# A change to a kernel

A Trainium2 kernel in raw Bass for eight cores. Each change is traced through the code before it is run; then its result is given, and at the end why.

## The inputs

From the reference program:

~~~python
kernel_name = 'mk_seq_postln_d2_jaxref_1024_09e852'
~~~

The reference program's inputs, by name, type and shape, before any split over the cores:

~~~text
L0_attn_x: float32 [8, 2048, 1024]
L0_attn_wq: float32 [1024, 256]
L0_attn_bq: float32 [256]
L0_attn_wqc: float32 [256, 896]
L0_attn_bqc: float32 [896]
L0_attn_wqr: float32 [1024, 128]
L0_attn_bqr: float32 [128]
L0_attn_wkv: float32 [1024, 256]
L0_attn_bkv: float32 [256]
L0_attn_wkr: float32 [1024, 128]
L0_attn_bkr: float32 [128]
L0_attn_wkc: float32 [256, 896]
L0_attn_bkc: float32 [896]
L0_attn_wv: float32 [256, 1024]
L0_attn_bv: float32 [1024]
L0_attn_wo: float32 [1024, 1024]
L0_attn_bo: float32 [1024]
L0_ffn_Wg: float32 [1024, 32]
L0_ffn_W1: float32 [32, 1024, 512]
L0_ffn_W2: float32 [32, 512, 1024]
L0_ffn_W3: float32 [32, 1024, 512]
L0_ffn_Ws1: float32 [1024, 1024]
L0_ffn_Ws2: float32 [1024, 1024]
L0_ffn_Ws3: float32 [1024, 1024]
L1_attn_wq: float32 [64, 1024]
L1_attn_wk: float32 [64, 1024]
L1_attn_wv: float32 [64, 1024]
L1_attn_wo: float32 [1024, 64]
L1_ffn_w_gate: int32 [3072, 1024]
L1_ffn_w_up: int32 [3072, 1024]
L1_ffn_w_down: int32 [1024, 3072]
~~~

## The kernel

This version passes the check below. Parts that the changes do not touch are left out, as marked.

~~~python
import math
import numpy as np
import ml_dtypes
import concourse.bass as bass
import concourse.mybir as mybir
from concourse.bass import IndirectOffsetOnAxis
from concourse.bass_utils import run_bass_kernel_spmd
F32 = mybir.dt.float32
BF16 = mybir.dt.bfloat16
I32 = mybir.dt.int32
U32 = mybir.dt.uint32
U8 = mybir.dt.uint8
# ... lines 13 to 15 left out
S = 2048
# ... lines 17 to 27 left out
for _c, _dd in UNITS:
    FIRST.append(FIRST[-1] + 4 * (_c + 1))
NSTEP = FIRST[-1]
STEP = []
for _u, (_c, _dd) in enumerate(UNITS):
    for _kb in range(4 * (_c + 1)):
        STEP.append((_u, _c, _dd, _kb))
MASKED = [0]
for _u, _c, _dd, _kb in STEP:
    MASKED.append(MASKED[-1] + (_kb >= 4 * _c))
# ... lines 38 to 40 left out
for _p in range(NSTEP // 2):
    SUMMED.append(SUMMED[-1] + (_p not in PAIR_LAST))
# ... lines 43 to 46 left out
AFTER = {q: p for p, q in enumerate(BEFORE) if q is not None}
# ... lines 48 to 51 left out
HSLOT = {u: i % 2 for i, u in enumerate(SWI)}
BANK = {"b0": 0, "b1": 1, "b2": 2, "b3": 3, "b4": 4, "b5": 5, "f6": 6, "f7": 7,
# ... lines 54 to 61 left out
def loads(p):
    if source(p)[0] in ("sh", "direct"):
        return [("wd", p, i) for i in range(6)]
    return [("wl", p)]
# ... lines 66 to 73 left out
def outproj_items(tt):
    out = []
    for hf in range(2):
        out += [([("op", tt, hf, i)], i == 3) for i in range(4)]
        out[-1][0].append(("oe", tt, hf))
# ... lines 79 to 84 left out
def norm_one(c):
# ... lines 86 to 88 left out
    for i in range(3):
        op[tc][i][0].append(("L1", ta, i))
        rt[ta][2 * i][0].append(("L1", tc, i))
    op[tc][5][0].append(("L2", ta))
    op[tc][6][0].append(("L3", ta))
    op[td][2][0].append(("L2", tb))
    op[td][4][0].append(("L3", tb))
    for late, tt in ((tb, tc), (tc, td)):
        rt[late][4][0].append(("L2", tt))
        rt[late][5][0].append(("L3", tt))
    if c:
        op[tb][0][0].insert(0, ("R2", c - 1))
        op[tb][4][0].insert(0, ("R3", c - 1))
        op[tb][6][0].append(("pl", 8 * c - 8))
        op[tb][7][0].append(("pl", 8 * c - 7))
        op[tb] = op[tb][:4] + [([("RX", c - 1), ("pf", c - 1)], True)] + op[tb][4:] + slot_table(c - 1)
    out = op[ta] + op[tb] + op[tc] + op[td] + rt[ta] + rt[tb] + rt[tc] + rt[td]
    if c == 2:
        out += [([("R2", c)], True), ([], True), ([], True), ([("RX", c), ("pf", c)], True), ([], True)]
        out += [([("R3", c)], True), ([], True), ([("pl", 8 * c), ("pl", 8 * c + 1)], True)] + slot_table(c)
    return out
def slot_table(c):
    out = [([("hot", 8 * c + i)] + ([("pl", 8 * c + i + 2)] if i < 6 else []), False) for i in range(7)]
    return out + [([("hot", 8 * c + 7), ("tb", c)], True)]
PACE = 0.9
def attention_steps(seq):
# ... lines 115 to 135 stand in the diff
    for c in range(NCH):
        e = FIRST[8 * c + 8]
        put(e + 2, ("SE", c), ("EV", 8 * c + 7))
        if c < 3:
            for i in range(4):
                put(e + 3 + (i if c else i // 2), ("RQ", c, i))
            put(e + (7 if c else 5), ("HL", c))
    queue, held, spread, credit = [], False, [], 0.0
    for g in range(NSTEP + 3):
        if g < NSTEP:
            seq.append(("S", g))
        if g >= 3:
            seq.append(("X", g - 3))
            if g % 2 == 0:
                seq.append(("SM", (g - 4) // 2))
        seq += fixed.get(g, [])
        for c in range(3):
            if g == FIRST[8 * c + 8] + (10 if c else 8):
                spread = [("BC", c, dd) for dd in range(8)]
        credit = min(credit + PACE, 2.0)
        if spread and not held:
            it = spread.pop(0)
            seq += [it, ("NO",) + it[1:]]
            if not spread:
                queue += norm_one(it[1])
        elif queue and (credit >= 1.0 or spread):
# ... lines 162 to 167 left out
def tail_steps(seq):
    def flat(slots):
        return [it for items, closed in slots for it in items]
    def gu(c, m):
        return [("gu", SH0, c, m)]
    def up(c, m):
        return [("up", SH0, c, m)]
    def dn(c, m):
        return [("dn", SH0, c, 2 * m), ("dn", SH0, c, 2 * m + 1)]
    def rows(tt):
        return [("tp", tt, 0, 0), ("tp", tt, 0, 1), ("te", tt, 0), ("tp", tt, 1, 0), ("tp", tt, 1, 1), ("te", tt, 1),
                ("xt", tt)]
    def logits(tt):
        return [("rt", tt, 0), ("rt", tt, 1), ("rl", tt)]
    def fold(tt):
        return [("rm", tt), ("re", tt)]
    seq += [("lt", c) for c in range(3)]
    seq += [("RQ", 3, i) for i in range(4)] + [("HL", 3)] + gu(0, 0) + gu(0, 1)
    for dd in range(8):
        seq += [("BC", 3, dd), ("NO", 3, dd)]
        if dd % 2:
            seq += [("ly3", 12 + dd // 2)]
        if dd == 4:
            seq += up(0, 0)
    seq += up(0, 1) + gu(0, 2) + [("cast", 14)] + loads(1)
# ... lines 193 to 199 stand in the diff
    seq += [("R2", 3)] + gu(2, 0) + [("RX", 3), ("pf", 3)] + up(2, 0) + gu(2, 1) + [("R3", 3)]
    seq += [("pl", 24), ("pl", 25)] + up(2, 1) + gu(2, 2)
    for j in range(24, 32):
        seq += [("hot", j)] + ([("pl", j + 2)] if j < 30 else [])
        if j == 25:
            seq += up(2, 2) + gu(2, 3)
        if j == 27:
            seq += up(2, 3) + dn(1, 1)
        if j == 29:
            seq += dn(1, 2) + dn(1, 3)
# ... lines 210 to 216 stand in the diff
def expert_steps(seq):
    late = loads(AFTER[0])
    for e in range(EXP):
        for m in range(4):
            seq.append(("eg", e, m))
            if e and m < 3:
                seq += [("ed", e - 1, 2 * m), ("ed", e - 1, 2 * m + 1), ("sc", 3 * (e - 1) + m)]
            if e + 1 < EXP and m < 3:
                b = 3 * (e + 1) + m
                seq.append(("tr", b))
                if b + NXG < NBLK:
                    seq.append(("gt", b + NXG))
            if e and m == 2:
                late += loads(AFTER[e]) if e in AFTER and AFTER[e] < FF0 else []
                if e == 27:
                    seq += [("lx2", c) for c in range(3)]
            take = 1 + m % 2
            seq += late[:take]
            late = late[take:]
    return late
def combine_steps(seq, late):
    for c in range(NCH):
        for m in range(4):
            seq.append(("gu", SH1, c, m))
            if c == 0:
# ... lines 242 to 245 left out
            else:
# ... lines 247 to 249 left out
                if (c, m) == (1, 1):
                    seq += late + loads(AFTER[31])
                if (c, m) == (2, 0):
                    seq += loads(AFTER[32])
    for tt in range(12, 16):
        combine_tile(seq, tt)
    seq += loads(AFTER[SH1])
    seq += [("Q", 0), ("M2b", 15), ("t2", 14), ("kv", 13), ("kv", 14), ("t2", 15), ("Q", 1), ("My", 15),
            ("kv", 15), ("en",), ("Q", 2), ("LM", 0), ("LM", 1), ("Q", 3)]
def combine_tile(seq, tt):
    for hf in range(2):
        seq.append(("dc", tt, hf))
    if tt + NYR < 16:
        seq.append(("yl", tt + NYR))
    seq.append(("M2a", tt))
    if tt >= 1:
        seq.append(("M2b", tt - 1))
    if tt >= 2:
        seq.append(("t2", tt - 2))
    if tt >= 3:
        seq.append(("kv", tt - 3))
def last_steps(seq):
# ... lines 272 to 275 left out
    for tt in range(4):
# ... lines 277 to 280 left out
    for i, (p, c) in enumerate(FFN_UNITS):
        for m in range(4):
            seq.append(("gu", p, c, m))
            tt = 4 * c + 4 + m
            if p == FF0 and c < 3:
                if m >= 2:
                    seq.append(("t3", tt - 2))
                seq += out(tt)
                if m:
                    seq.append(("N2b", tt - 1))
            if p == FF0 + 1 and c < 3:
                seq += [[("N2b", 4 * c + 7), ("t3", 4 * c + 6)], [("t3", 4 * c + 7)], [], []][m]
            if i:
                q, b = FFN_UNITS[i - 1]
                seq += [("dn", q, b, 2 * m), ("dn", q, b, 2 * m + 1)]
                if q == NPASS - 1:
                    seq.append(("Za", 4 * b + m))
                    if 4 * b + m:
                        seq.append(("Zb", 4 * b + m - 1))
                if m == 3 and b == 3 and q in AFTER:
                    seq += loads(AFTER[q])
    for t in range(4):
        seq += [("dn", NPASS - 1, 3, 2 * t), ("dn", NPASS - 1, 3, 2 * t + 1), ("Za", 12 + t), ("Zb", 11 + t)]
    seq.append(("Zb", 15))
def build_sequence():
    seq = []
    for c in range(NCH):
        seq += [("A", c, m) for m in (4, 5)] + [("RP", c, nm) for nm in "qk"] \
            + [("A", c, m) for m in range(4)] + [("G7", c)] + ([("B", c - 2)] if c >= 2 else [])
        if c + 2 < NCH:
# ... lines 311 to 325 stand in the diff
    combine_steps(seq, late)
    last_steps(seq)
    return seq
SEQ = build_sequence()
class SelfSem:
    def __init__(self, eng, handle):
        self.eng = eng
        self.handle = handle
        self.n = 0
    def mark(self, instr):
        self.n += 1
        return instr.then_inc(self.handle, 1)
    def wait(self):
        self.eng.wait_ge(self.handle, self.n)
class Kern:
    def __init__(self):
        nc = bass.Bass("TRN2", target_bir_lowering=False, dynamic_dma_scratch_size=8192)
        self.nc = nc
        self.sems = {}
        self.filled = {}
        self.taken = {}
        self.done = {}
        d = {}
        def din(name, shape, dt=F32):
            d[name] = nc.dram_tensor(name, shape, dt, kind="ExternalInput").ap()
        def dmid(name, shape, dt):
# ... lines 352 to 374 left out
        def sb(name, shape, dt):
            return nc.alloc_sbuf_tensor(name, shape, dt).ap()
        self.psum = nc.alloc_psum_tensor("psum", [128, 4096], F32).ap()
        self.bA = sb("bA_s", [128, 6], F32)
        self.bqc = sb("bqc_s", [128, 7], F32)
        self.bkc = sb("bkc_s", [128, 7], F32)
        self.tri = sb("tri_s", [128, 128], BF16)
        self.upper = sb("upper_s", [128, 128], BF16)
        self.identb = sb("identb_s", [128, 128], BF16)
        self.identf = sb("identf_s", [128, 128], F32)
        self.normsel = sb("normsel_s", [128, 64], BF16)
        self.sumsel = sb("sumsel_s", [128, 60], BF16)
        self.pairsel = sb("pairsel_s", [128, 64], BF16)
        self.diagsel = sb("diagsel_s", [128, 8], F32)
        self.iota = sb("iota_s", [128, 128], F32)
        self.number = sb("number_s", [128, 64], F32)
        self.wg = sb("wg_s", [128, 256], F32)
        self.foldsel = sb("foldsel_s", [128, 32], F32)
        self.negmb = sb("negmb", [128, 32], F32)
        self.nr = sb("nr", [128, 8], F32)
        self.diag = sb("diag", [128, 8], F32)
        self.mhalf = sb("mhalf", [128, 1], F32)
        self.st = sb("st", [128, 4 * 24], F32)
        self.lgc = sb("lgc", [128, 128], F32)
        self.m8 = sb("m8", [128, 32], F32)
        self.ix8 = sb("ix8", [128, 32], U32)
        self.ixf = sb("ixf", [128, 16], F32)
        self.t4 = sb("t4", [128, 16], F32)
        self.se = sb("se", [128, 4], F32)
        self.pos = sb("pos", [128, 16], F32)
        self.jj = sb("jj", [128, 16], F32)
        self.lane = sb("lane", [128, 16], F32)
        self.blk = sb("blk", [128, 16], F32)
# ... lines 408 to 414 stand in the diff
        return self.scr[:, off:off + elems * size].bitcast(dt)
    def memory(self):
        f = lambda off, n: self.at(off, n, F32)
        h = lambda off, n: self.at(off, n, BF16)
        self.y = f(0, 16 * 1024).rearrange("p (t d) -> p t d", t=16)
        self.wA = h(0, 6 * 1024).rearrange("p (m k n) -> p m k n", m=6, k=8)
        self.wc = {"k": h(12288, 1792).rearrange("p (k n) -> p k n", k=2),
# ... lines 422 to 429 stand in the diff
        self.k = h(98304, 32 * 512).rearrange("p (c d n) -> p c d n", c=4, d=8)
        self.v = h(131072, 128 * 128).rearrange("p (t d n) -> p t d n", t=16, d=8)
        self.wo = h(163840, 8192).rearrange("p (k n) -> p k n", k=8)
        self.sq = h(163840, 16 * 512).rearrange("p (i n) -> p i n", i=16)
        self.cos = [f(180224 + 4096 * i, 512) for i in range(2)]
        self.sin = [f(182272 + 4096 * i, 512) for i in range(2)]
        self.rot = {"q": f(188416, 512), "k": f(190464, 512)}
        self.rope = {"q": f(192512, 512), "k": f(194560, 512)}
        self.E = [h(180224 + 2048 * i, 1024).rearrange("p (i n) -> p i n", i=2) for i in range(NE)]
        self.xb = [h(o, 1024) for o in (190464, 206848)]
        self.hot = [f(190464 + 1024 * i, 256).rearrange("p (s n) -> p s n", s=2) for i in range(2)]
        self.val = [f(192512 + 1536 * i, 384).rearrange("p (s w b) -> p s w b", s=2, w=2) for i in range(2)]
        self.xtf = [f(o, 1024).rearrange("p (k n) -> p k n", k=8) for o in (192512, 90112)]
        self.sub = f(192512, 128)
        self.oh = h(193024, 512)
        self.tmp = f(194048, 512)
        self.xtb = [h(o, 1024).rearrange("p (k n) -> p k n", k=8) for o in (196608, 208896)]
        self.bo_f = f(196608, 1024)[64:65, :]
        self.biassel = h(203776, 128)[64:128, :]
        self.lgt = f(198656, 128)
        self.mtot = f(199168, 32)
        self.bo2 = h(200704, 1024)[64:128, :]
        self.ones = f(202752, 128)
        self.rec = f(203776, 512)[0:64, :]
        self.hl = h(205824, 512)
        self.xT = h(98304, 16 * 1024).rearrange("p (t k n) -> p t k n", t=16, k=8)
# ... lines 456 to 473 left out
        self.kv = h(94208, 2048).rearrange("p (t n) -> p t n", t=16)
# ... lines 475 to 480 left out
    def bank(self, slot, n=1):
        b = BANK[slot]
        return self.psum[:, b * 512:(b + n) * 512]
    def take(self, slot, key):
        n = self.taken.get(slot, 0)
        self.taken[slot] = n + 1
        self.filled[key] = (slot, n + 1)
        return n, self["free_" + slot], self["full_" + slot]
    def use(self, key):
        slot, n = self.filled[key]
        return self["full_" + slot], n, self["free_" + slot], slot
    def stats(self, tt):
        return self.st[:, (tt % 4) * 24:(tt % 4) * 24 + 24]
def pass_end(p):
    if SH0 < p < SH1:
        return ("ed", p - 1, 5)
    return ("dc", 15, 1) if p == SH1 else ("dn", p, 3, 7)
def fslot(i):
    return "f6" if i % 2 == 0 else "f7"
def xtf(K, tt):
    return K.xtf[tt % 2 if tt >= 12 else 0]
def filler(tt, i):
    return "f7" if tt < 12 else fslot(i)
def wait_pass(K, eng, p):
    if BEFORE[p] is not None:
        full, n, free, slot = K.use(pass_end(BEFORE[p]))
        eng.wait_ge(full, n)
    elif p == 1:
        eng.wait_ge(K["ctx"], NSTEP)
    elif p == 2:
        eng.wait_ge(K["ctx"], NSTEP)
        full, n, free, slot = K.use(("op", 15, 1))
        eng.wait_ge(full, n)
    elif p == 3:
# ... lines 515 to 526 stand in the diff
    for k in range(8):
        if order == 0 and k % 4 == 0:
            t.wait_ge(K["xt%d_%d" % (c % 2, k // 4)], 16 * (c // 2 + 1))
        mm = t.matmul(K.bank(slot), K.wA[:, m, k, :], x[:, k, :], start=(k == 0), stop=(k == 7))
    mm.then_inc(full, 1)
def pe_value(K, t, c, j):
    tt, hf = j // 2, j % 2
    if c == 0 and j == 0:
        t.wait_ge(K["wv"], 16)
# ... lines 536 to 547 stand in the diff
    nm, m = ("k", i) if i < 7 else ("q", i - 7)
    if c == 0 and i == 0:
# ... lines 550 to 563 stand in the diff
    mm.then_inc(full, 1)
def pe_norms(K, t, c, w, h):
    slot = "f7" if c == 3 else fslot(w)
    if h == 0:
        n, free, full = K.take(slot, ("N", c, w))
        if c == 0 and w == 0:
            t.wait_ge(K["const"], 16 * 14)
        if n:
            t.wait_ge(free, n)
    t.wait_ge(K["sq" + "qk"[w]], 8 * c + 4 * h + 4)
    for j in range(4):
        mm = t.matmul(K.bank(slot)[32 * j:32 * j + 32, :], K.normsel[:, 32 * h:32 * h + 32],
                      K.sq[:, 8 * w + 4 * h + j, :], start=(h == 0), stop=(h == 1))
    if h == 1:
        mm.then_inc(K["full_" + slot], 1)
def pe_bound(K, t, c):
    n, free, full = K.take("f7", ("B", c))
    t.wait_ge(free, n)
    t.wait_ge(K["diag"], c + 1)
# ... lines 583 to 591 stand in the diff
    j = max(kb - 4 * c, 0)
    ps = K.psum[:, (g % 2) * 1024:(g % 2 + 1) * 1024].rearrange("p (i n) -> p i n", i=2)
    for i in range(2):
        po = 64 * i
        mm = t.matmul(ps[:, i, 128 * j:512],
                      K.k[po:po + 64, kb // 4, dd, (kb % 4) * 128:(kb % 4 + 1) * 128],
                      K.q[po:po + 64, c, dd, 128 * j:512], start=True, stop=True)
    mm.then_inc(K["score"], 1)
def pe_context(K, t, g):
    u, c, dd, kb = STEP[g]
    nkb = 4 * (c + 1)
    if kb >= 4 * c:
# ... lines 604 to 611 stand in the diff
        mm = t.matmul(ps[64 * i:64 * i + 64, 128 * j:512], K.v[:, kb, dd, 64 * i:64 * i + 64],
                      K.E[g % NE][:, i, 128 * j:512], start=(kb == 0), stop=(kb == nkb - 1))
    mm.then_inc(K["ctx"], 1)
def pe_sums(K, t, pair):
    u, c, dd, kb = STEP[2 * pair]
    if dd == 0 and kb == 0:
        n, free, full = K.take("f6", ("SM", c))
        t.wait_ge(free, n)
    sel = K.sumsel[:, 28 - 4 * dd:60 - 4 * dd]
    for odd in (1, 0):
        j = max(kb + odd - 4 * c, 0)
        for i in range(2):
            row = 64 * odd + 32 * i
            mm = t.matmul(K.bank("f6")[row:row + 32, 128 * j:512], sel,
                          K.E[(2 * pair + odd) % NE][:, i, 128 * j:512],
                          start=(dd == 0 and kb == 0), stop=(dd == 7 and kb + 2 == 4 * (c + 1)))
    mm.then_inc(K["full_f6" if pair in PAIR_LAST else "summed"], 1)
def pe_broadcast(K, t, c, dd):
    slot = "f7" if c < 3 else fslot(dd)
    n, free, full = K.take(slot, ("BC", c, dd))
    t.wait_ge(free, n)
    t.wait_ge(K["hl"], c + 1)
    for i in range(2):
        r = 32 * i + 4 * dd
        mm = t.matmul(K.bank(slot)[64 * i:64 * i + 64, :], K.pairsel[:, r:r + 1].broadcast_to([128, 64]),
                      K.hl, start=True, stop=True)
# ... lines 638 to 646 left out
    slot = filler(tt, hf)
    if i == 0:
        n, free, full = K.take(slot, ("op", tt, hf))
# ... lines 650 to 654 left out
        mm = t.matmul(K.bank(slot), K.q[:, c, k, r * 128:(r + 1) * 128],
                      K.wo[:, k, hf * 512:(hf + 1) * 512], start=False, stop=(k == 7))
# ... lines 657 to 659 left out
    slot = filler(tt, hf)
    if i == 0:
        n, free, full = K.take(slot, ("tp", tt, hf))
# ... lines 663 to 667 left out
        mm = t.transpose(K.bank(slot)[:, j * 128:(j + 1) * 128], K.y[:, tt, k * 128:(k + 1) * 128],
                         K.identf)
    if i == 1:
        mm.then_inc(K["full_" + slot], 1)
def pe_router(K, t, tt, i):
    slot = filler(tt, tt)
    if i == 0:
        n, free, full = K.take(slot, ("rt", tt))
        t.wait_ge(free, n)
        for hf in range(2):
            f, m, evacuated, s = K.use(("tp", tt, hf))
            t.wait_ge(evacuated, m)
    for j in range(4):
        k = 4 * i + j
        mm = t.matmul(K.bank(slot)[32 * j:32 * j + 32, 0:128], K.wg[:, k * 32:(k + 1) * 32], xtf(K, tt)[:, k, :],
                      start=(i == 0), stop=(i == 1))
# ... lines 684 to 687 left out
    slot = filler(4 * c, 1)
    if i == 0:
        n, free, full = K.take(slot, ("tb", c))
# ... lines 691 to 693 left out
        mm = t.matmul(K.bank(slot)[:, 0:192], K.hot[j % 2][:, q, :], K.val[j % 2][:, q, :, :],
                      start=(i == 0 and q == 0), stop=(i == 7 and q == 1))
    mm.then_inc(K["full_" + slot if i == 7 else "placed"], 1)
def pe_router_fold(K, t, tt):
    slot = filler(tt, tt + 1)
    n, free, full = K.take(slot, ("rm", tt))
    t.wait_ge(free, n)
    f, m, evacuated, s = K.use(("rt", tt))
    t.wait_ge(evacuated, m)
    t.matmul(K.bank(slot)[:, 0:32], K.lgt, K.foldsel, start=True, stop=True).then_inc(full, 1)
def pe_prefix(K, t, c):
    slot = filler(4 * c, 0)
    n, free, full = K.take(slot, ("pf", c))
    t.wait_ge(free, n)
    t.wait_ge(K["M"], c + 1)
    ones = K.sumsel[:, 28:29].broadcast_to([128, 128])
    for r in range(4):
        o = K.bank(slot)[:, r * 32:(r + 1) * 32]
        mm = t.matmul(o, K.upper, K.M[:, r * 32:(r + 1) * 32], start=True, stop=False)
        for s in range(r):
            mm = t.matmul(o, ones, K.M[:, s * 32:(s + 1) * 32], start=False, stop=False)
        mm = t.matmul(o, ones, K.mrun, start=False, stop=True)
    mm.then_inc(full, 1)
def act_proj(K, a, c, m):
    full, n, free, slot = K.use(("A", c, m))
# ... lines 719 to 725 stand in the diff
    full, n, free, slot = K.use(("C", c, i))
    a.wait_ge(full, n)
    dst = K.k[:, c, m, :] if nm == "k" else K.q[:, c, m, :]
    b = K.bkc if nm == "k" else K.bqc
    a.activation(dst, K.bank(slot), AF.Gelu, bias=b[:, m:m + 1]).then_inc(free, 1)
def act_rope_gelu(K, a, c):
    a.wait_ge(K["roped"], 2 * c + 2)
    a.activation(K.q[:, c, 7, :], K.rope["q"], AF.Gelu).then_inc(K["g7"], 1)
    a.activation(K.k[:, c, 7, :], K.rope["k"], AF.Gelu).then_inc(K["g7"], 1)
def act_exp(K, a, g):
    u, c, dd, kb = STEP[g]
    a.wait_ge(K["score"], g + 1)
    if dd == 0 and kb == 0:
        full, n, copied, slot = K.use(("B", c))
        a.wait_ge(copied, n)
    if g >= NE:
        pair = (g - NE) // 2
        if pair in PAIR_LAST:
            full, n, copied, slot = K.use(("SM", PAIR_LAST[pair]))
            a.wait_ge(full, n)
        else:
            a.wait_ge(K["summed"], SUMMED[pair + 1])
    j = max(kb - 4 * c, 0)
    ps = K.psum[:, (g % 2) * 1024:(g % 2 + 1) * 1024].rearrange("p (i n) -> p i n", i=2)
    a.activation(K.E[g % NE][:, :, 128 * j:512], ps[:, :, 128 * j:512], AF.Exp,
# ... lines 751 to 770 left out
def dve_rope(K, v, c, nm):
    m = 4 if nm == "q" else 5
    full, n, free, slot = K.use(("A", c, m))
    if c == 0 and nm == "q":
        v.wait_ge(K["bias"], 16 * 4)
    if nm == "q":
# ... lines 777 to 780 left out
    ps, sin, r, x = K.bank(slot), K.sin[c % 2], K.rot[nm], K.rope[nm]
# ... lines 782 to 786 left out
def dve_value(K, v, c, j):
    tt, hf = 4 * c + j // 2, j % 2
    full, n, free, slot = K.use(("V", c, j))
# ... lines 790 to 793 left out
def dve_square(K, v, c, dd):
    if dd < 7:
        full, n, free, slot = K.use(("C", c, dd))
# ... lines 797 to 799 left out
    if c and dd == 0:
        full, n, free, slot = K.use(("N", c - 1, 1))
# ... lines 802 to 804 left out
def dve_norm_max(K, v, own, c, w):
    full, n, free, slot = K.use(("N", c, w))
# ... lines 807 to 816 left out
    full, n, free, slot = K.use(("B", c))
    v.wait_ge(full, n)
    v.tensor_copy(K.negmb[:, c * 8:(c + 1) * 8], K.bank(slot)[:, 0:8]).then_inc(free, 1)
def dve_mask(K, v, g):
    u, c, dd, kb = STEP[g]
    j = kb - 4 * c
# ... lines 823 to 826 left out
def dve_evac(K, v, u):
# ... lines 828 to 830 left out
        full, n, normed, slot = K.use(("BC", c - 1, dd))
        v.wait_ge(normed, n)
    v.tensor_copy(K.cx[:, dd, :], K.bank("d%d" % (4 + u % 2))).then_inc(K["cxe"], 1)
def dve_sums(K, v, c):
    full, n, free, slot = K.use(("SM", c))
# ... lines 836 to 846 left out
    full, n, free, slot = K.use(("SM", c))
# ... lines 848 to 853 left out
        full, n, free, slot = K.use(("BC", c - 1, 7))
# ... lines 855 to 858 left out
def dve_norm(K, v, c, dd):
    full, n, free, slot = K.use(("BC", c, dd))
    v.wait_ge(full, n)
    v.wait_ge(K["cxe"], 8 * c + dd + 1)
# ... lines 863 to 870 left out
def dve_outproj(K, v, tt, hf):
    full, n, free, slot = K.use(("op", tt, hf))
    if hf == 0:
        v.wait_ge(K["ly%d" % (tt // 4) if tt < 12 else "ly3_%d" % (tt - 12)], 16)
# ... lines 875 to 912 left out
    full, n, free, slot = K.use(("tp", tt, hf))
# ... lines 914 to 925 left out
        full, n, free, slot = K.use(("tp", tt, hf))
# ... lines 927 to 932 left out
        full, n, copied, slot = K.use(("tb", 2))
# ... lines 934 to 938 left out
    full, n, free, slot = K.use(("tp", tt, 1))
# ... lines 940 to 946 left out
        full, n, free, slot = K.use(("tp", tt, hf))
# ... lines 948 to 950 left out
    full, n, free, slot = K.use(("rt", tt))
# ... lines 952 to 957 left out
    full, n, free, slot = K.use(("pf", c))
# ... lines 959 to 983 left out
    v.scalar_tensor_tensor(K.lane, K.jj, -128.0, K.pos, ALU.mult, ALU.add).then_inc(K["slot"], 1)
# ... lines 985 to 1003 left out
    full, n, free, slot = K.use(("tb", c))
# ... lines 1005 to 1009 left out
    prior, m, added, s = K.use(("tb", c - 1))
# ... lines 1011 to 1024 left out
    full, n, free, slot = K.use(("rm", tt))
# ... lines 1026 to 1029 left out
        full, n, free, slot = K.use(("rm", 4 * c + r))
# ... lines 1031 to 1059 left out
def pe_gate_up(K, t, p, c, m):
    s = SET[p]
    if m == 0:
# ... lines 1063 to 1070 left out
        elif p == FF0:
            for tt in (4 * c + 2, 4 * c + 3):
                full, n, evacuated, slot = K.use(("t3", tt))
                t.wait_ge(evacuated, n)
    slot = "p%d" % (m % 2)
    n, free, full = K.take(slot, ("gu", p, c, m))
# ... lines 1077 to 1086 left out
def pe_down(K, t, p, c, j):
# ... lines 1088 to 1094 left out
    slot = "d%d" % (4 + hf)
    n, free, full = K.take(slot, ("dn", p, c, j))
    if n:
        t.wait_ge(free, n)
    else:
        t.wait_ge(K["cxe"], 32)
    for k in range(4):
        mm = t.matmul(K.bank(slot), hb[:, k, r * 128:(r + 1) * 128],
                      K.w2[s][:, k, hf * 512:(hf + 1) * 512], start=(k == 0), stop=(k == 3))
# ... lines 1104 to 1112 left out
    slot = "d%d" % (4 + hf)
    n, free, full = K.take(slot, ("dc", tt, hf))
    t.wait_ge(free, n)
    for k in range(4):
        mm = t.matmul(K.bank(slot), hb[:, k, r * 128:(r + 1) * 128],
                      K.w2[s][:, k, hf * 512:(hf + 1) * 512], start=(k == 0), stop=False)
    t.wait_ge(K["yr%d" % (tt % NYR)], 16 * (tt // NYR + 1))
    for j in range(4):
        mm = t.matmul(K.bank(slot), K.identb, K.yr[tt % NYR][:, j, hf * 512:(hf + 1) * 512], start=False, stop=(j == 3))
    mm.then_inc(full, 1)
def pe_expert_gate_up(K, t, e, m):
    p = e + 1
    s = SET[p]
    if m == 0:
        t.wait_ge(K[LOADED[p][0]], LOADED[p][1])
        for b in (3 * e + 1, 3 * e + 2):
            full, n, evacuated, slot = K.use(("tr", b))
            t.wait_ge(evacuated, n)
    slot = "p%d" % (m % 2)
    n, free, full = K.take(slot, ("eg", e, m))
# ... lines 1133 to 1148 left out
    slot = "d%d" % (4 + hf)
    n, free, full = K.take(slot, ("ed", e, j))
    t.wait_ge(free, n)
    for k in range(4):
        mm = t.matmul(K.bank(slot), hb[:, k, r * 128:(r + 1) * 128],
                      K.w2[s][:, k, hf * 512:(hf + 1) * 512], start=(k == 0), stop=(k == 3))
    mm.then_inc(full, 1)
def pe_rows(K, t, b):
    slot = fslot(b)
    n, free, full = K.take(slot, ("tr", b))
# ... lines 1159 to 1161 left out
        mm = t.transpose(K.bank(slot).bitcast(BF16)[:, k * 128:(k + 1) * 128],
                         K.xg[b % NXG][:, k * 128:(k + 1) * 128], K.identb)
    mm.then_inc(full, 1)
def pe_rows_back(K, t, tt, norm):
    slot = "d%d" % (4 + tt % 2) if norm == 3 and tt < 4 else fslot(tt)
    n, free, full = K.take(slot, ("t%d" % norm, tt))
# ... lines 1168 to 1170 left out
        mm = t.transpose(K.bank(slot).bitcast(BF16)[:, k * 128:(k + 1) * 128],
                         K.xb2[tt % 2][:, k * 128:(k + 1) * 128], K.identb)
    mm.then_inc(full, 1)
def pe_keyval(K, t, tt):
    slot = fslot(tt)
    n, free, full = K.take(slot, ("kv", tt))
    t.wait_ge(free, n)
    f, m, evacuated, s = K.use(("t2", tt))
    t.wait_ge(evacuated, m)
# ... lines 1180 to 1182 left out
        mm = t.matmul(K.bank(slot)[:, 0:128], K.xT[:, tt, k, :], K.l1wkv[:, k, :],
                      start=(k == 0), stop=(k == 7))
    mm.then_inc(full, 1)
def pe_query(K, t, c):
    slot = "d%d" % (4 + c % 2)
    n, free, full = K.take(slot, ("Q", c))
    t.wait_ge(free, n)
    for tt in (4 * c + 2, 4 * c + 3):
        f, m, evacuated, s = K.use(("t2", tt))
        t.wait_ge(evacuated, m)
    o = K.bank(slot)[0:64, :].rearrange("p (t n) -> p t n", t=4)
    for k in range(8):
        mm = t.matmul(o, K.l1wq[:, k, :], K.xT[:, 4 * c:4 * c + 4, k, :], start=(k == 0), stop=(k == 7))
    mm.then_inc(full, 1)
def pe_energy(K, t):
    n, free, full = K.take("p0", ("en",))
    t.wait_ge(free, n)
    for tt in (14, 15):
        f, m, evacuated, s = K.use(("kv", tt))
        t.wait_ge(evacuated, m)
    for tt in range(16):
        mm = t.matmul(K.bank("p0")[0:64, 0:64], K.kv[:, tt, 64:128], K.kv[:, tt, 0:64],
                      start=(tt == 0), stop=(tt == 15))
    mm.then_inc(full, 1)
def pe_linear_map(K, t, hf):
    slot = fslot(hf)
    n, free, full = K.take(slot, ("LM", hf))
    t.wait_ge(free, n)
    f, m, evacuated, s = K.use(("en",))
    t.wait_ge(evacuated, m)
    t.matmul(K.bank(slot)[0:64, :], K.en, K.l1wo[:, hf * 512:(hf + 1) * 512], start=True,
             stop=True).then_inc(full, 1)
def pe_linear_out(K, t, tt, hf):
    slot = lslot(tt, hf)
    n, free, full = K.take(slot, ("ou", tt, hf))
    t.wait_ge(free, n)
    f, m, evacuated, s = K.use(("LM", hf))
    t.wait_ge(evacuated, m)
    f, m, evacuated, s = K.use(("Q", tt // 4))
    t.wait_ge(evacuated, m)
# ... lines 1223 to 1225 left out
    full, n, free, slot = K.use(("gu", p, c, m))
# ... lines 1227 to 1233 left out
    full, n, free, slot = K.use(("eg", e, m))
# ... lines 1235 to 1238 left out
    full, n, free, slot = K.use(("tr", b))
# ... lines 1240 to 1246 left out
    full, n, free, slot = K.use(("ed", e, j))
# ... lines 1248 to 1261 left out
    full, n, free, slot = K.use(("t3", tt - 2) if tt >= 2 else ("t2", tt + 14))
# ... lines 1263 to 1271 left out
    full, n, free, slot = K.use(("t%d" % norm, tt))
# ... lines 1273 to 1276 left out
    full, n, free, slot = K.use(("Q", c))
# ... lines 1278 to 1281 left out
    full, n, free, slot = K.use(("LM", 1))
# ... lines 1283 to 1292 left out
    full, n, free, slot = K.use(("gu", p, c, m))
# ... lines 1294 to 1296 left out
def dve_down(K, v, p, c, j):
    full, n, free, slot = K.use(("dn", p, c, j))
    tt, hf = 4 * c + j // 2, j % 2
# ... lines 1300 to 1306 left out
    else:
        f, m, added, s = K.use(("dn", p - 1, c, j))
# ... lines 1309 to 1318 left out
    full, n, free, slot = K.use(("eg", e, m))
# ... lines 1320 to 1326 left out
    full, n, free, slot = K.use(("ed", e, j))
# ... lines 1328 to 1336 left out
def dve_combine(K, v, tt, hf):
    full, n, free, slot = K.use(("dc", tt, hf))
    f, m, added, s = K.use(("dn", SH0, tt // 4, 2 * (tt % 4) + hf))
# ... lines 1340 to 1346 left out
    full, n, free, slot = K.use(("ou", tt, hf))
# ... lines 1348 to 1365 left out
    prior = ("t%d" % norm, tt - 2) if tt >= 2 else ("t%d" % (norm - 1), tt + 14)
    if prior in K.filled:
        full, n, free, slot = K.use(prior)
# ... lines 1369 to 1371 left out
def dve_keyval(K, v, tt):
    full, n, free, slot = K.use(("kv", tt))
    v.wait_ge(full, n)
    v.tensor_copy(K.kv[:, tt, :], K.bank(slot)[:, 0:128]).then_inc(free, 1)
def dve_energy(K, v):
    full, n, free, slot = K.use(("en",))
# ... lines 1378 to 1380 left out
    full, n, free, slot = K.use(("LM", 0))
# ... lines 1382 to 1408 left out
def tensor_program(K, t):
    for it in SEQ:
        kind, at = it[0], it[1:]
        if kind == "A":
            pe_proj(K, t, *at)
        elif kind == "V":
# ... lines 1415 to 1417 left out
        elif kind == "N":
# ... lines 1419 to 1443 left out
        elif kind == "dn":
# ... lines 1445 to 1455 left out
        elif kind == "kv":
# ... lines 1457 to 1465 left out
def scalar_program(K, a):
    for it in SEQ:
        kind, at = it[0], it[1:]
        if kind == "A" and at[1] < 4:
# ... lines 1470 to 1478 left out
        elif kind == "L2" and at[0] >= 12:
# ... lines 1480 to 1506 left out
def vector_program(K, v):
    own = SelfSem(v, K["dve"])
    v.memset(K.mrun, 0.0)
    for it in SEQ:
# ... lines 1511 to 1515 left out
        elif kind == "V":
# ... lines 1517 to 1521 left out
        elif kind == "NQ":
            dve_norm_max(K, v, own, at[0], 0)
        elif kind == "NM":
# ... lines 1525 to 1542 left out
        elif kind == "L1":
            dve_norm1_stats(K, v, own, *at)
        elif kind == "L2" and at[0] < 12:
# ... lines 1546 to 1566 left out
        elif kind == "dn":
# ... lines 1568 to 1574 left out
        elif kind in ("M2a", "N2a", "Za"):
            dve_aggregate(K, v, at[0], {"M": 2, "N": 3, "Z": 4}[kind[0]])
        elif kind == "M2b" or (kind == "N2b" and at[0] >= 4):
            dve_norm_row(K, v, at[0], 2 if kind == "M2b" else 3)
        elif kind == "kv":
# ... lines 1580 to 1593 left out
def pool_square(K, g, c, dd):
    if dd < 7:
        full, n, free, slot = K.use(("C", c, 7 + dd))
# ... lines 1597 to 1599 left out
    if c and dd == 0:
        full, n, free, slot = K.use(("N", c - 1, 0))
# ... lines 1602 to 1604 left out
def pool_bound(K, g, own, c):
    for w in range(2):
        full, n, free, slot = K.use(("N", c, w))
# ... lines 1608 to 1616 left out
        full, n, free, slot = K.use(("B", c - 1))
        g.wait_ge(full, n)
    g.tensor_scalar(K.diag, K.diagsel, nr(6), None, ALU.mult).then_inc(K["diag"], 1)
def pool_cast(K, g, k):
    if k >= 2:
        g.wait_ge(K["cast%d" % (k % 2)], 16 * (k // 2))
    if k == 14:
        g.wait_ge(K["ly3_1"], 16)
    g.dma_start(K.stage[k], K.d["wex"][STAGED[k]],
                max_dma_last_dim=4096).then_inc(K["cast%d" % (k % 2)], 16)
# ... lines 1627 to 1635 left out
        full, n, free, slot = K.use(("gu", SH0, 3, 3))
        g.wait_ge(full, n)
    g.memset(K.xg[i], 0.0).then_inc(K["xgz"], 1)
def pool_gather(K, g, b):
# ... lines 1640 to 1648 left out
        full, n, free, slot = K.use(("tr", b - NXG))
        g.wait_ge(full, n)
    g.indirect_dma_start(K.xg[b % NXG], None, K.xn1, IndirectOffsetOnAxis(K.token[:, b:b + 1], 0),
                         bounds_check=K.edge["rows"], oob_is_err=False).then_inc(K["xg%d" % (b % NXG)], 16)
def pool_scatter(K, g, b):
    for hf in range(2):
        full, n, evacuated, slot = K.use(("ed", b // 3, 2 * (b % 3) + hf))
        g.wait_ge(evacuated, n)
# ... lines 1657 to 1659 left out
def pool_weights(K, g, p, i):
    s, (kind, w) = SET[p], source(p)
    if p == SH0 and i in (0, 4):
        full, n, free, slot = K.use(("op", 7 if i == 0 else 11, 1))
# ... lines 1664 to 1666 left out
    src = K.d["wsh" if kind == "sh" else "wex"][w][:, 2048 * i:2048 * (i + 1)]
    if i < 4:
        g.dma_start(K.w13f[s][:, 2048 * i:2048 * (i + 1)], src).then_inc(K[LOADED[p][0]], 16)
    else:
        g.dma_start(K.w2f[s][:, 2048 * (i - 4):2048 * (i - 3)], src).then_inc(K[LOADED[p][3]], 16)
# ... lines 1672 to 1683 left out
def gpsimd_program(K, g):
    own = SelfSem(g, K["pool"])
    K.edge = {"rows": g.to_reg(S - 1), "pairs": g.to_reg(4 * S - 1)}
# ... lines 1687 to 1696 left out
    for it in SEQ:
        kind, at = it[0], it[1:]
        if kind == "lx":
            full, n, free, slot = K.use(("A", at[0] - 2, 3))
# ... lines 1701 to 1706 left out
        elif kind == "NM":
            pool_bound(K, g, own, *at)
        elif kind == "lwo":
            for w in range(2):
                full, n, free, slot = K.use(("N", 3, w))
                g.wait_ge(full, n)
            g.dma_start(K.wo, K.d["wo"].rearrange("p (k n) -> p k n", k=8)).then_inc(K["wo"], 16)
        elif kind == "cast":
            pool_cast(K, g, *at)
        elif kind == "gt":
# ... lines 1717 to 1725 left out
        elif kind in ("M2a", "N2a", "Za"):
            pool_rstd(K, g, own, at[0], {"M": 2, "N": 3, "Z": 4}[kind[0]])
def sync_rope_tables(K, s, c):
    s.dma_start(K.cos[c % 2], K.d["ropecos"][:, c * 512:(c + 1) * 512]).then_inc(K["cs%d" % (c % 2)], 16)
    s.dma_start(K.sin[c % 2], K.d["ropesin"][:, c * 512:(c + 1) * 512]).then_inc(K["cs%d" % (c % 2)], 16)
def sync_constants(K, s):
    d = K.d
    for i in range(2):
        s.wait_ge(K["xt0_%d" % i], 16)
    s.dma_start(K.normsel, d["normsel"]).then_inc(K["const"], 16)
    s.dma_start(K.ones, d["ones"]).then_inc(K["const"], 16)
    s.dma_start(K.diagsel, d["diagsel"]).then_inc(K["const"], 16)
    s.dma_start(K.sumsel, d["sumsel"]).then_inc(K["const"], 16)
    s.dma_start(K.pairsel, d["pairsel"]).then_inc(K["const"], 16)
    s.dma_start(K.tri, d["tri"]).then_inc(K["const"], 16)
    s.dma_start(K.upper, d["upper"]).then_inc(K["const"], 16)
    s.dma_start(K.identb, d["identb"]).then_inc(K["const"], 16)
    s.dma_start(K.identf, d["identf"]).then_inc(K["const"], 16)
    s.dma_start(K.iota, d["iota"]).then_inc(K["const"], 16)
    s.dma_start(K.number, d["number"]).then_inc(K["const"], 16)
    s.dma_start(K.wg, d["wg"]).then_inc(K["const"], 16)
    s.dma_start(K.biassel, d["biassel"]).then_inc(K["const"], 16)
    s.dma_start(K.foldsel, d["foldsel"]).then_inc(K["const"], 16)
    sync_rope_tables(K, s, 1)
    s.dma_start(K.bo_f, d["bo"]).then_inc(K["bo"], 16)
def sync_rows_in(K, s, c):
# ... lines 1752 to 1757 stand in the diff
    s.dma_start(K.y[:, 4 * c:4 * c + 4, :],
                K.d["xr"].rearrange("(t p) d -> p t d", p=128)[:, 4 * c:4 * c + 4, :]).then_inc(
                    K["ly%d" % c], 16)
def sync_last_rows_in(K, s, tt):
    full, n, normed, slot = K.use(("BC", 3, 2 * (tt - 12) + 1))
    s.wait_ge(normed, n)
    full, n, normed, slot = K.use(("BC", 3, 2 * (tt - 12)))
    s.wait_ge(normed, n)
    s.dma_start(K.y[:, tt, :], K.d["xr"][tt * 128:(tt + 1) * 128, :]).then_inc(K["ly3_%d" % (tt - 12)], 16)
def sync_weights(K, s, p):
    wait_pass(K, s, p)
    k = STAGED.index(p - 1)
    s.wait_ge(K["cast%d" % (k % 2)], 16 * (k // 2 + 1))
    s.dma_start(K.w13f[SET[p]], K.stage[k][:, 0:8192]).then_inc(K[LOADED[p][0]], 16)
    s.dma_start(K.w2f[SET[p]], K.stage[k][:, 8192:12288]).then_inc(K[LOADED[p][3]], 16)
def sync_tokens(K, s, c, again):
    if not again:
        s.wait_ge(K["score"], FIRST[31] + 4 * (c + 1))
        for i in range(2):
            s.wait_ge(K["x1s%d" % i], 16 * (2 * c + 2))
    elif c < 3:
        full, n, free, slot = K.use(("ed", 26, 5))
        s.wait_ge(full, n)
    else:
        for i in range(NOG):
# ... lines 1783 to 1790 left out
        full, n, free, slot = K.use(("dc", tt - NYR, 1))
# ... lines 1792 to 1794 left out
def sync_program(K, s):
# ... lines 1796 to 1802 left out
    for it in SEQ:
# ... lines 1804 to 1807 left out
        elif kind == "ly":
# ... lines 1809 to 1811 left out
        elif kind == "L2":
# ... lines 1813 to 1836 left out
    K = Kern()
# ... lines 1838 to 1856 left out
def prep_shared(inputs):
    f = np.float32
    bf = ml_dtypes.bfloat16
    a = {nm: np.asarray(inputs["L0_attn_" + nm], f) for nm in
# ... lines 1861 to 1895 left out
    w = {nm: np.asarray(inputs["L0_ffn_" + nm], f) for nm in ("Wg", "W1", "W2", "W3", "Ws1", "Ws2", "Ws3")}
# ... lines 1897 to 1902 left out
    gate, up = (np.asarray(inputs["L1_ffn_w_" + nm]).T for nm in ("gate", "up"))
# ... lines 1904 to 1906 left out
    l1 = {nm: np.asarray(inputs["L1_attn_" + nm], f).T for nm in ("wq", "wk", "wv", "wo")}
# ... lines 1908 to 1911 left out
def kernel(**inputs):
    x = np.asarray(inputs["L0_attn_x"], np.float32)
    shared = prep_shared(inputs)
    K = build_program()
    in_maps = []
    for c in range(8):
# ... lines 1918 to 1921 left out
        in_maps.append(m)
    res = run_bass_kernel_spmd(K.nc, in_maps, core_ids=list(range(8)))
    return np.stack([np.asarray(r["y_out"]) for r in res.results], axis=0)
~~~

## The check

Each version is built for the chip and then run in the instruction-level simulator with its race detector on. The run must end, and the outputs must be finite and agree with the reference within bounds. A version can fail by a data race, a semaphore race, a deadlock, NaN or inf, wrong values, a read of memory that it has not written, or a refusal by the build. The simulator fills memory that was never written with NaN and refuses most reads of bytes that still belong to an earlier tile.

## Change 1, to the kernel above

~~~diff
--- before.py
+++ after.py
@@ -115,21 +115,20 @@
     fixed = {}
     def put(g, *items):
         fixed.setdefault(g, []).extend(items)
-    put(12, *[("N", 3, 0, h) for h in range(2)], ("NQ", 3))
-    put(14, *[("N", 3, 1, h) for h in range(2)])
-    put(15, ("NM", 3))
+    for k in range(24):
+        put(1 + 3 * k // 2, ("V", 1 + k // 8, k % 8))
+    put(9, *[("N", 3, 0, h) for h in range(2)], ("NQ", 3))
+    put(12, *[("N", 3, 1, h) for h in range(2)], ("NM", 3))
     put(3, ("B", 2))
-    put(18, ("lwo",))
+    put(13, ("lwo",), ("cast", 2))
     put(24, ("B", 3))
-    put(19, ("cast", 2))
-    put(22, ("cast", 3))
-    for k in range(4, 10):
-        put(46 + 25 * (k - 4), ("cast", k))
+    put(40, ("ly", 1), ("ly", 2))
+    for k in range(3, 11):
+        put(20 + 20 * (k - 3), ("cast", k))
     put(188, *[("wd", SH0, i) for i in range(4)])
-    for k in range(10, 13):
-        put(206 + 25 * (k - 10), ("cast", k))
+    for k in range(11, 14):
+        put(200 + 22 * (k - 11), ("cast", k))
     put(270, ("wd", SH0, 4), ("wd", SH0, 5))
-    put(288, ("cast", 13))
     for u in range(31):
         if u % 8 != 7:
             put(FIRST[u + 1] + 2, ("EV", u))
@@ -193,7 +192,7 @@
     seq += flat(outproj_items(12)) + up(0, 2) + gu(0, 3) + flat(outproj_items(13))
     seq += [("L1", 12, i) for i in range(3)] + up(0, 3) + gu(1, 0)
     seq += flat(outproj_items(14)) + [("L3", 12), ("L2", 12), ("L3", 13)] + dn(0, 0) + flat(outproj_items(15))
-    seq += loads(2) + rows(12) + [("L2", 13)] + dn(0, 1) + rows(13) + [("L1", 14, i) for i in range(3)]
+    seq += loads(2) + [("cast", 15)] + rows(12) + [("L2", 13)] + dn(0, 1) + rows(13) + [("L1", 14, i) for i in range(3)]
     seq += up(1, 0) + gu(1, 1) + logits(12) + [("L3", 14), ("L2", 14)] + dn(0, 2) + fold(12) + logits(13)
     seq += [("L3", 15)] + up(1, 1) + dn(0, 3) + fold(13) + rows(14) + [("L2", 15)] + gu(1, 2) + rows(15)
     seq += logits(14) + up(1, 2) + gu(1, 3) + fold(14) + logits(15) + up(1, 3) + dn(1, 0) + fold(15)
@@ -210,7 +209,7 @@
     seq += [("tb", 3)] + [("gt", b) for b in range(4)] + loads(3)
     for m in range(4):
         seq += gu(3, m) + up(3, m) + dn(2, m)
-    seq += [("gt", 4), ("gt", 5), ("cast", 15)]
+    seq += [("gt", 4), ("gt", 5)]
     seq += dn(3, 0) + dn(3, 1) + dn(3, 2) + dn(3, 3)
     for b in range(3):
         seq += [("tr", b), ("gt", b + NXG)]
@@ -311,15 +310,13 @@
             seq.append(("lx", c + 2))
         if c == 1:
             seq += [("cast", 0), ("cast", 1)]
-        for j in range(8):
-            seq.append(("V", c, j))
-            if c and j % 2:
-                seq.append(("N", c - 1, j // 4, j // 2 % 2))
-        if c:
-            seq += [("NQ", c - 1), ("NM", c - 1)]
+        if c == 0:
+            seq += [("V", 0, j) for j in range(8)]
+        else:
+            seq += [("N", c - 1, w, h) for w in range(2) for h in range(2)] + [("NQ", c - 1), ("NM", c - 1)]
         for i in range(14):
             seq.append(("C", c, i))
-    seq += [("ly", 0), ("ly", 1), ("ly", 2)]
+    seq += [("ly", 0)]
     attention_steps(seq)
     tail_steps(seq)
     late = expert_steps(seq)
@@ -408,7 +405,7 @@
         self.wt = sb("wt", [128, 16], F32)
         self.M = sb("M", [128, 128], BF16)
         self.mrun = sb("mrun", [128, 32], BF16)
-        self.scr = sb("scratch", [128, 210944], U8)
+        self.scr = sb("scratch", [128, 212992], U8)
         self.memory()
     def at(self, off, elems, dt):
         size = 2 if dt == BF16 else 4
@@ -422,8 +419,10 @@
                    "q": h(15872, 1792).rearrange("p (k n) -> p k n", k=2)}
         self.wv = h(19456, 2048).rearrange("p (k n) -> p k n", k=2)
         self.xt = [h(23552 + 8192 * i, 4096).rearrange("p (k n) -> p k n", k=8) for i in range(2)]
-        self.lat = {"kv": h(39936, 1024).rearrange("p (k n) -> p k n", k=2),
-                    "q": h(41984, 1024).rearrange("p (k n) -> p k n", k=2)}
+        self.lat = {("kv", c): h(o, 1024).rearrange("p (k n) -> p k n", k=2)
+                    for c, o in enumerate((39936, 206848, 208896, 210944))}
+        for c in range(4):
+            self.lat["q", c] = h(41984, 1024).rearrange("p (k n) -> p k n", k=2)
         self.bv_b = f(44032, 1024)
         self.cx = f(49152, 8 * 512).rearrange("p (d n) -> p d n", d=8)
         self.q = h(65536, 32 * 512).rearrange("p (c d n) -> p c d n", c=4, d=8)
@@ -515,12 +514,14 @@
         eng.wait_ge(K["score"], NSTEP)
         full, n, free, slot = K.use(("gu", SH0, 2, 3))
         eng.wait_ge(full, n)
+def p_slot(c, i):
+    return "b%d" % ((i if c == 0 else 28 + 20 * (c - 1) + (i if i < 6 else i - 8)) % 6)
 def pe_proj(K, t, c, m):
     x = K.xt[c % 2]
     if c == 0:
         t.wait_ge(K["wA%d" % m], 16)
     order = (m - 4) % 6
-    slot = "b%d" % ((28 * c + order) % 6)
+    slot = p_slot(c, order)
     n, free, full = K.take(slot, ("A", c, m))
     if n:
         t.wait_ge(free, n)
@@ -536,12 +537,12 @@
     if j == 0:
         full, n, evacuated, slot = K.use(("A", c, 1))
         t.wait_ge(evacuated, n)
-    slot = "b%d" % ((28 * c + 6 + j) % 6)
+    slot = p_slot(0, 6 + j) if c == 0 else "f7"
     n, free, full = K.take(slot, ("V", c, j))
     if n:
         t.wait_ge(free, n)
     for k in range(2):
-        mm = t.matmul(K.bank(slot), K.lat["kv"][:, k, tt * 128:(tt + 1) * 128],
+        mm = t.matmul(K.bank(slot), K.lat["kv", c][:, k, tt * 128:(tt + 1) * 128],
                       K.wv[:, k, hf * 512:(hf + 1) * 512], start=(k == 0), stop=(k == 1))
     mm.then_inc(full, 1)
 def pe_content(K, t, c, i):
@@ -550,14 +551,17 @@
         t.wait_ge(K["wkc"], 16)
     if c == 0 and i == 7:
         t.wait_ge(K["wqc"], 16)
+    if i == 0 and c:
+        full, n, evacuated, slot = K.use(("A", c, 1))
+        t.wait_ge(evacuated, n)
     if i == 7:
         full, n, evacuated, slot = K.use(("A", c, 3))
         t.wait_ge(evacuated, n)
-    slot = "b%d" % ((28 * c + 14 + i) % 6)
+    slot = p_slot(c, 14 + i)
     n, free, full = K.take(slot, ("C", c, i))
     if n:
         t.wait_ge(free, n)
-    src = K.lat["kv"] if nm == "k" else K.lat["q"]
+    src = K.lat["kv" if nm == "k" else "q", c]
     for k in range(2):
         mm = t.matmul(K.bank(slot), K.wc[nm][:, k, m * 128:(m + 1) * 128], src[:, k, :],
                       start=(k == 0), stop=(k == 1))
@@ -583,9 +587,10 @@
     t.matmul(K.bank("f7")[:, 0:8], K.ones, K.diag, start=True, stop=True).then_inc(full, 1)
 def pe_score(K, t, g):
     u, c, dd, kb = STEP[g]
+    if g < 2:
+        for b in (2 * g, 2 * g + 1):
+            t.wait_ge(K["free_b%d" % b], K.taken["b%d" % b])
     if g == 0:
-        for b in range(6):
-            t.wait_ge(K["free_b%d" % b], K.taken["b%d" % b])
         t.wait_ge(K["g7"], 8)
     if g >= 2:
         t.wait_ge(K["exp"], g - 1)
@@ -604,8 +609,11 @@
         t.wait_ge(K["msk"], MASKED[g + 1])
     else:
         t.wait_ge(K["exp"], g + 1)
-    if kb == 0 and u >= 2:
-        t.wait_ge(K["cxe"], u - 1)
+    if kb == 0:
+        if u < 2:
+            t.wait_ge(K["free_b%d" % (4 + u)], K.taken["b%d" % (4 + u)])
+        else:
+            t.wait_ge(K["cxe"], u - 1)
     j = max(kb - 4 * c, 0)
     ps = K.bank("d%d" % (4 + u % 2))
     for i in range(2):
@@ -719,7 +727,7 @@
     a.wait_ge(full, n)
     if c == 0 and m == 0:
         a.wait_ge(K["bias"], 16 * 4)
-    a.activation(K.lat["kv" if m < 2 else "q"][:, m % 2, :], K.bank(slot), AF.Gelu,
+    a.activation(K.lat["kv" if m < 2 else "q", c][:, m % 2, :], K.bank(slot), AF.Gelu,
                  bias=K.bA[:, m:m + 1]).then_inc(free, 1)
 def act_content(K, a, c, i):
     nm, m = ("k", i) if i < 7 else ("q", i - 7)
@@ -1752,6 +1760,7 @@
     if c == 0:
         full, n, free, slot = K.use(("C", 3, 13))
         s.wait_ge(full, n)
+    if c == 1:
         for j in (6, 7):
             full, n, evacuated, slot = K.use(("V", 3, j))
             s.wait_ge(evacuated, n)
~~~

### Trace

1. The hunks in order.
 - `attention_steps`: puts V(1..3) at steps 1 to 35 and N(3,·), NQ, NM and `lwo` earlier. `ly` 1 and 2 move to 40, and casts 2 to 13 are re-spaced.
 - `tail_steps`: `cast` 15 goes from after `gt` 5 to just after `loads(2)`.
 - `build_sequence`: V only for c=0, N(c-1) before C(c), only `ly` 0 at the end.
 - `scratch`: 210944 to 212992 bytes.
 - `memory`: `lat["kv", c]` at 39936, 206848, 208896 and 210944; one `lat["q"]` at 41984.
 - `p_slot`: new bank rotation; V of c≥1 goes to `f7`.
 - `pe_content`: a wait on A(c,1).
 - `pe_score` and `pe_context`: the six-bank wait is split.
 - `act_proj`: new keys.
 - `sync_rows_in`: the V(3,6), V(3,7) waits move from c=0 to c=1.

2. Space. Small tensors: bA, bqc, bkc 80; tri, upper, identb 768; identf 512; normsel, sumsel, pairsel 376; diagsel 32; iota 512; number 256; wg 1024; foldsel 128; negmb 128; nr, diag 64; mhalf 4; st 384; lgc 512; m8, ix8 256; ixf, t4 128; se 16; pos, jj, lane, blk 256; wt 64; M 256; mrun 64. The total is 5820, and with 212992 it is 218812. The SBUF page of the Trainium skill gives 224 KiB active, 229376 bytes. The constructor's `dynamic_dma_scratch_size=8192` leaves 221184. Rounding each small tensor up to 32 bytes adds under 100, so 2.3 KiB remain. The last view ends at 210944+2048 = 212992, exactly the end of `scr`.

3. Bank rotation. For c=0 `p_slot` gives i%6 with i 0..27: A 0..5, V 6..13, C 14..27. For c=1, A gives 28..33 and C (i=14..27) gives 28+6..28+19 = 34..47; c=2 begins at 48, c=3 at 68 and ends at 87. The numbering has no holes. Every take waits on `free` at its own prior count, so any bank choice would still be guarded.

4. `lat` lifetimes. Is `lat["kv", c]` written before it is read? `act_proj` writes it under `("kv", c)` for m 0 and 1. C(c,0) now waits A(c,1) for c≥1; for c=0, V(0,0) waits it and precedes C on PE. V(c,0) for c≥1 keeps the wait. The single q buffer is rewritten by A(c+1,2) on ACT only after that matmul's `full`, and PE completes matmuls in program order, after C(c,13).

5. Overlap of the new views. 206848 is `xb[1]`, 208896 is `xtb[1]`; `hl` ends at 205824+1024 = 206848, so it only touches the edge. Can an `xb` write land while V(1) still reads? V steps are 1+3k//2: k=0 at 1, k=7 at 11, k=15 at 23, k=23 at 35. The first normalisation work is queued after the BC spread, which begins at FIRST[8]+8 = 40. L2 for rows below 12 runs on DVE, which earlier waited each V's `full` in `dve_value`; a transposed-row copy waits a later PE `full`. The left-out memory lines may hold further views, but the printed ones are ordered.

6. V on `f7` among its neighbours. V occupies 1,2,4,5,7,8,10,11,13,14,16,17,19,20,22,23,25,...,35. B2 is at 3, N(3,0) at 9, N(3,1) at 12 and B3 at 24, none sharing a step. N halves are put together, so no V falls between them. Each take waits for the preceding evacuation: V(1,6) at 10 waits for what NQ at 9 releases, and N(3,1) at 12 for V(1,7)'s release. BC(0,0) comes at 40, after V(3,7). Every item depends on earlier sequence positions, and B3 at 24 follows NM 3 at 12, whose Pool part waits B2's `full` from 3. No cycle appears.

7. K.v before context. c=1 units start at g=32, and X(32) is issued at 35. V(2,0) at 13 waits for V(1,7)'s release on `f7`, so PE knows all of V(1) is in SBUF. BC(0,0) at 40 does the same for V(3). V(2) is covered by V(3,0)'s take at 25. V(0) sits in b banks whose reuse by C made PE wait already. That ordering does not rest on the removed wait.

8. The split wait in `pe_score`. Score g writes banks 2(g%2) and 2(g%2)+1: g=0 waits b0, b1, g=1 waits b2, b3. Context u=0 uses bank 4 and u=1 bank 5 at kb==0, with the waits on b4 and b5. `K.taken` is final there because the last b take is C(3,13). Does an early score need a k or q tile still being evacuated from b4 or b5? Only C(3) tiles can be outstanding there, first read at FIRST[24], after both waits. Dim 7 is covered by `g7` at 8. E overlays the rope tables, and `g7` follows `roped`, so exp 0 is safe too.

9. `ly`. y tile rows c occupy bytes 16384c to 16384(c+1). `ly` 0 covers wA, wc k and the start of wc q, last read by C(3,13), whose `full` is still waited. `ly` 1 at 16384..32768 hits wv at 19456, now live to step 35; it waits V(3,6) and V(3,7) evacuated, which follow their matmuls. `ly` 2 at 32768..49152 hits xt[1], lat kv 0, lat q and bv_b at 44032; sync issues it after the `ly` 1 waits, and those also end DVE's reads of bv_b. Thus the moved wait travels with the bytes it protects.

10. N, squares and `lwo`. N(c-1) now stands before C(c), so the square code's waits on N(c-1,·) still refer to an earlier item. `lwo` at 13 overwrites sq at 163840 after waiting both N(3,w) `full`; N(3,1) is at 12.

11. Casts. Order stays 0..15: cast 2 at 13, 3..10 at 20..160, 11..13 at 200, 222, 244, 14 in the tail, then 15. Cast k waits 16·(k//2) on its parity semaphore, so two DMAs never share one unfinished. Cast 15 waits 112 from cast 13. `sync_weights` for its pass waits 128 and comes later. `stage` is defined in left-out lines; sixteen 24 KiB rows cannot be SBUF, so its bytes are not contended there.

12. Weighing. No fault followed. The riskiest new access is `ly` 1 over wv, with `ly` 2 over bv_b behind it, while V runs inside attention; `if c == 1:` with the V(3,6), V(3,7) waits closes it. Residual doubt is the 2.3 KiB space margin and unseen views above 206848. The forecast is that the version passes.

Verdict before the run: it passes the check (chance of passing: 85 in 100).

### Result

The version passed the check. It also gave the right result on a Trainium2 chip.

## Why change 1 passed

A near version failed with a data race:

~~~text
RaceCondition: Single-core race (core 0)
READ(scratch) without proper synchronization with prior op WRITE(scratch) which is Activation instruction #21, but this READ is only synchronized with Activation instructions through #20.
Prior Instruction I-16998 : ACT Activation out=[dt.bfloat16@scratch_set+103424:[[106496, 128], [1, 512]]] in=[dt.float32@psum_set:[[4096, 128], [1, 512]], dt.float32@bA_s_set:[[6, 128], [1, 1]], 1, 0] func=ActivationFunctionType.Gelu  update:S[free_b0]++1
[cut]
~~~

From that version to this one:

~~~diff
--- before.py
+++ after.py
@@ -552,4 +552,7 @@
     if c == 0 and i == 7:
         t.wait_ge(K["wqc"], 16)
+    if i == 0 and c:
+        full, n, evacuated, slot = K.use(("A", c, 1))
+        t.wait_ge(evacuated, n)
     if i == 7:
         full, n, evacuated, slot = K.use(("A", c, 3))
~~~

The place most easily broken is the read of `lat["kv", c]` by C(c,0). Formerly V(c,0), with its wait on ("A", c, 1), came before C(c,0) on PE. Change 1 sends V of c≥1 into attention, after C, so that wait no longer comes first. The lines `if i == 0 and c:` and `t.wait_ge(evacuated, n)` put it back. For c = 0, V(0,0) still stands ahead of C(0,0) and waits.

The near version lacks just those lines. Its message names the write: bfloat16 element 103424 is byte 206848, the first half of `lat["kv", 1]`, released on `free_b0`. A(1,0) has order 2, so bank (28+2)%6 = 0. Activation #1 to #20 are 4 A, 2 G7 and 14 C of chunk 0, so #21 is A(1,0). The cut message does not name the reader, but the first item in the sequence that reads those bytes is C(1,0), and the lines that differ only add a wait before it. C(1,0) is on bank 34%6 = 4, whose last user was the rope projection that DVE evacuates. PE's newest Activation wait was then #20, C(0,13), met when A(1,3) reused b3.

The restored wait is on A(1,1)'s release, which follows A(1,0) on ACT, a strict FIFO by the TensorE page of the Trainium skill. The deciding rule, that a cross-engine read must be ordered after its write, comes from the message.

The trace in hindsight. Step 4 decided it: "C(c,0) now waits A(c,1) for c≥1" is the very wait the near version lacked. Step 12 ranked `ly` 1 over wv as riskiest, while the near run raced at the latent read. Among the steps resting on left-out lines are 5 (other views, the DVE wait on V's `full`), 6 (what NQ releases), 7 (FIRST values from UNITS, as also in 5), 8 (the banks behind d4 and d5), 9 (the reads of bv_b), 10 (the square code's waits) and 11 (where `stage` lives). The result settles the doubts of step 12, the space margin and the unseen views, for this version.

To carry over. When matmuls that carried the wait for a shared operand are moved later in the sequence, check that the first remaining reader on that engine waits for the operand's writer itself; its bank's `free` wait may belong to another engine's evacuation.
